# A change to a kernel

A Trainium2 kernel in raw Bass. Each change is traced through the code before it is run; then its result is given, and at the end why.

## The inputs

From the reference program:

~~~python
kernel_name = 'mk_conv_preact_d4_conv_nchw1024_r2_3c9fa2'
~~~

The reference program's inputs, by name, type and shape:

~~~text
x: float32 [8, 512, 32, 32]
L0_conv_conv_w: float32 [512, 537]
L0_conv_conv_b: float32 [512]
L1_conv_in_proj_w: float32 [1536, 512]
L1_conv_in_proj_b: float32 [1536]
L1_conv_dw_w: float32 [512, 1, 3]
L1_conv_dw_b: float32 [512]
L1_conv_dbc_w: float32 [34, 512]
L1_conv_dbc_b: float32 [34]
L1_conv_A_log: float32 [2, 8]
L1_conv_Dparam: float32 [2]
L1_conv_mobius: float32 [2, 4]
L1_conv_out_proj_w: float32 [512, 512]
L1_conv_out_proj_b: float32 [512]
L2_conv_weight: float32 [512, 512]
L2_conv_bias: float32 [512, 1]
L3_conv_weight: float32 [512, 512]
L3_conv_bias: float32 [512, 1]
~~~

## The kernel

This version passes the check below. Parts that the changes do not touch are left out, as marked.

~~~python
from contextlib import ExitStack
import numpy as np
import concourse.bass as bass
from concourse import mybir
F32, F16, I32 = mybir.dt.float32, mybir.dt.float16, mybir.dt.int32
ALU, ACT, AX = mybir.AluOpType, mybir.ActivationFunctionType, mybir.AxisListType
P = 128
B, C, H, W = 8, 512, 32, 32
N = H * W
KC = C // P
HALF = 512
NT = N // P
S, HEADS = 8, 2
DH = C // HEADS
J = 1 + 2 * S
ROW = DH + J
G = 16
T8 = 8
TAPS = 25
ROWS_T = P // W
# ... lines 21 to 26 stand in the diff
    v = np.arange(P)
    parts = {}
    parts["ident"] = np.eye(P)
    parts["upto"] = v[:, None] <= v[None, :]
# ... lines 31 to 35 left out
    parts["ones"] = np.ones((P, P))
    blocks = [(s, size) for size in (128, 64, 32, 16) for s in range(0, P, size)]
    left, right = np.zeros((P, HEADS, G)), np.zeros((P, HEADS, G))
    keep = np.ones((P, HEADS))
# ... lines 40 to 52 left out
    n = np.arange(N).reshape(NT, P).T
    y, x = n // W, n % W
    inside = np.zeros((P, NT, 5, 5))
    for r in range(5):
        for c in range(5):
            inside[:, :, r, c] = ((y + r - 2 >= 0) & (y + r - 2 < H) & (x + c - 2 >= 0) & (x + c - 2 < W))
    parts["inside"] = inside
    step = np.arange(W - 1, dtype=np.float32) / np.float32(W - 1)
# ... lines 61 to 70 left out
def build(nc, d):
    at, packed = constants()
    with ExitStack() as ctx:
        def sb(name, shape, dt=F32):
            return ctx.enter_context(nc.sbuf_tensor(name, shape, dt))
        def sem(name):
            return ctx.enter_context(nc.semaphore(name))
        w_hi = {"L0": sb("w0_hi", [P, KC, C], F16), "in": sb("win_hi", [P, KC, 3 * C], F16),
                "L2": sb("w2_hi", [P, KC, C], F16), "L3": sb("w3_hi", [P, KC, C], F16)}
        w_lo = {"L0": sb("w0_lo", [P, KC, C], F16), "in": sb("win_lo", [P, KC, 3 * C], F16),
                "L2": sb("w2_lo", [P, KC, C], F16), "L3": sb("w3_lo", [P, KC, C], F16)}
        w_corr = sb("w_corr", [P, C], F16)
        w_out = sb("w_out", [P, KC, C])
        w_dbc = sb("w_dbc", [P, KC, HEADS * J])
        cst = sb("cst", [P, packed.shape[1]])
        def const(name):
            o, n = at[name]
            return cst[:, o:o + n]
        ident, upto, after, same8, after8 = map(const, ("ident", "upto", "after", "same8", "after8"))
        x = sb("x", [P, KC, N])
        x_next = sb("x_next", [P, KC, N])
        even = sb("even", [P, KC * N + 16])
        odd = sb("odd", [P, KC * N])
        gate = sb("gate", [P, KC, N])
        res = sb("res", [P, KC, N])
        rows = sb("rows", [P, HEADS * NT * ROW])
        work = sb("work", [P, 2 * N])
        work2 = sb("work2", [P, 7 * DH])
        arg8 = sb("arg8", [P, NT * T8, S])
        mvc = sb("mvc", [P, NT, T8, S])
        mv = sb("mv", [P, 2, NT, G])
        mv8 = sb("mv8", [P, NT, T8])
        md8 = sb("md8", [P, NT * T8])[:, :]
        gam = sb("gam", [P, NT])
        sm = sb("sm", [P, 8, 16])
        bn = sb("bn", [P, KC, 2, 6])
        st = sb("st", [P, KC, 6])
        bn_next = sb("bn_next", [P, KC, 2, 6])
        st_next = sb("st_next", [P, KC, 6])
        minus_half = sb("minus_half", [P, 1])[:, :]
        par = sb("par", [P, 64])
        corr = sb("corr", [P, 2 * HALF], F16)
# ... lines 113 to 119 stand in the diff
        even_hi, even_lo = pair(even)
        odd_hi, odd_lo = pair(odd)
        conv_in = even[:, 0:KC * (N + 2)].rearrange("p (b n) -> p b n", b=KC)
        conv_out = res[:, 2:4, :]
        yscan = even[:, 0:KC * N].rearrange("p (h c d) -> p h c d", h=HEADS, c=NT)
        rows4 = rows[:, :].rearrange("p (h t r) -> p h t r", h=HEADS, t=NT)
# ... lines 126 to 133 stand in the diff
        pfac, qfac, pT, qT = (xn[:, a * N:(a + 1) * N] for a in range(4))
        mmat = work[:, 0:N]
        diag = work[:, N:2 * N]
        normed = work[:, :].rearrange("p (b n) -> p b n", b=4)
        tmp = work2[:, 0:3 * HALF].rearrange("p (b n) -> p b n", b=3)
        hst = work2[:, :].rearrange("p (c d) -> p c d", c=7)
        bdbc_sb = sb("bdbc_sb", [P, HEADS * J])
        ps = [ctx.enter_context(nc.psum_tensor(f"bank{i}", [P, HALF], F32)) for i in range(8)]
        gn_ps = ps[7][:, 0:2]
        first_ps = ps[7][:, 0:2 * KC]
        gram_ps = lambda t: ps[t // 2][:, (t % 2) * WIN:(t % 2 + 1) * WIN]
        tok_banks = ((4, 5), (6, 3))
        yt_banks = ((3, 4), (5, 6), (3, 4), (5, 6))
        dh_bank = lambda c: 5 + (c // 2) % 2
        bank_of = ([4, 5, 6, 0, 1, 2, 3, 4] + [0, 1, 2, 3, 5, 6, 4, 0] + [1, 2] * 8
# ... lines 149 to 154 stand in the diff
        B0, BIN, BCONV, BOUT, BL2, BL3, TAP, WMAX, SCL, INV = 0, 4, 16, 20, 24, 28, 32, 44, 48, 52
        WI = {"L0": 0, "in": 1, "L2": 2, "L3": 3}
        names = """w_in_L0 w_in_in w_in_L2 w_in_L3 w_hi_L0 w_hi_in w_hi_L2 w_hi_L3 w_lo_L0 w_lo_in w_lo_rest
# ... lines 158 to 164 stand in the diff
            yt_mm y_gate y_res silu2 half_in""".split()
        s = {n: sem(n) for n in names}
# ... lines 167 to 174 stand in the diff
                   fac_mv=8, fac_mm=2 * HEADS, fac_arg=3 * HEADS, fac_exp=3 * HEADS, fac_gam=HEADS, fac_pq=2 * HEADS,
                   fac_8=5 * HEADS, fac_diag=HEADS, fac_tp=4 * HEADS, fac_ptq=4 * HEADS, mm_m=2 * HEADS,
                   m_ev=2 * HEADS, dh_mm=4 * HEADS, h_st=7 * HEADS, y_mm=4 * HEADS, y_ev=4 * HEADS,
                   y_out0=16, y_out1=16, y_in0=16 * NT, y_in1=16 * NT, yt_mm=KC, y_gate=2 * KC, y_res=2 * KC, silu2=8)
# ... lines 179 to 181 left out
        def wait(eng, name, i, n):
            if n or name in primed:
                eng.wait_ge(s[name], i * per[name] + n + primed.get(name, 0))
# ... lines 185 to 189 left out
        def add(eng, i, u, src, base):
# ... lines 191 to 194 left out
            c = slice(half * HALF, (half + 1) * HALF)
            eng.tensor_tensor(x[:, o, c], src[:, o, c], tmp[:, u % 3, :], ALU.add).then_inc(s[added(u)[0]], 1)
# ... lines 197 to 211 left out
        score_rows = (odd[:, KC * C:KC * C + HEADS * N], xn[:, 0:HEADS * N])
        cmp_room = (rows[:, 0:N + 2 * P], xn[:, HEADS * N:(HEADS + 1) * N + 2 * P])
        score_col = md8[:, 0:HEADS * NT]
        counts = sm[:, 0:3, :]
        mob = sb("mob", [P, 40])
        rank_sum = sb("rank_sum", [P, HEADS * NT])
        wmax = sb("wmax", [P, 17])
        @block.sync
        def _(eng):
            def weights(name):
                src, n = wsrc[name]
# ... lines 223 to 228 stand in the diff
            for k in range(KC):
                eng.dma_start(x_next[:, k, :], d["x"][0, k * P:(k + 1) * P, :]).then_inc(s["x_in"], 16)
            weights("in")
            weights("L2")
            weights("L3")
            eng.dma_start(w_dbc[:, :, :], d["wdbct"].rearrange("(k p) o -> p k o", p=P)).then_inc(s["par_in"], 16)
# ... lines 235 to 244 stand in the diff
                if first:
                    for u in (3, 7):
                        wait(eng, added(u)[0], i, added(u)[1])
                    eng.dma_start(score_rows[1], d_score.rearrange("p q -> (p q)").unsqueeze(0).broadcast_to([P, HEADS * N])).then_inc(s["score_in"], 16)
# ... lines 249 to 254 left out
                if not last:
                    wait(eng, "y_mm", i, 4 * HEADS)
                    for k in range(KC):
                        eng.dma_start(x_next[:, k, :], d["x"][bass.ds(i + 1, 1), k * P:(k + 1) * P, :].rearrange("a p n -> (a p) n")).then_inc(s["x_in"], 16)
                for k in range(KC):
                    wait(eng, added(28 + k)[0], i, added(28 + k)[1])
                    eng.dma_start(d["out"][bass.ds(i, 1), k * P:(k + 1) * P, :].rearrange("a p n -> (a p) n"), x[:, k, :]).then_inc(s["x_out"], 16)
            image(0, False)
            with eng.Fori(1, B - 1) as i:
                image(i, False)
            image(B - 1, True)
            eng.wait_ge(s["x_out"], B * per["x_out"] + primed["x_out"])
        @block.gpsimd
# ... lines 268 to 273 stand in the diff
                for k in range(KC):
                    wait(eng, "gn_var", i, 4 * (g - 1) + k + 1)
                    eng.tensor_tensor(st[:, k, 4:5], st[:, k, 3:4], minus_half, ALU.pow).then_inc(s["gn_rstd"], 1)
            def first_rstd(i):
                wait(eng, "first_step", i, 4)
                eng.tensor_tensor(st_next[:, :, 4], st_next[:, :, 3], minus_half.broadcast_to([P, KC]), ALU.pow).then_inc(s["first_rstd"], 1)
            first_rstd(0)
            def image(i, last):
                first = isinstance(i, int) and i == 0
                eng.memset(gram[:, :, 0:2], 0.0).then_inc(s["gram_pad"], 1)
                eng.memset(gram[:, :, 2 + WIN:PITCH], 0.0).then_inc(s["gram_pad"], 1)
                eng.memset(gram[:, 0, 2:2 + 64], 0.0).then_inc(s["gram_pad"], 1)
                eng.memset(gram[:, NT - 1, 2 + WIN - 64:2 + WIN], 0.0).then_inc(s["gram_pad"], 1)
# ... lines 287 to 294 stand in the diff
                        eng.tensor_tensor(w_lo["in"][:, k, :], v, w_hi["in"][:, k, :], ALU.subtract).then_inc(s["w_lo_in"], 1)
                for u in range(4):
                    add(eng, i, u, x_next, 0)
                rstd(i, 1)
                wait(eng, "gemm_done", i, 8)
                eng.nop(nofuse=True)
                eng.memset(conv_in[:, :, 0:N + 2:N + 1], 0.0).then_inc(s["conv_pad"], 1)
# ... lines 302 to 304 left out
                for h in range(HEADS):
                    if first:
                        eng.wait_ge(s["p_rank"], h + 1)
                        eng.nop(nofuse=True)
                    for t in range(NT):
                        eng.indirect_dma_start(d_scan[h], bass.IndirectOffsetOnAxis(ap=rank[:, h, t:t + 1], axis=0),
                                               rows4[:, h, t, :], None).then_inc(s[f"scattered{h}"], 16)
                def diagonal(h):
                    wait(eng, "fac_8", i, 5 * h + 5)
                    wait(eng, "m_ev", i, 2 * h)
                    eng.tensor_tensor(diag.rearrange("p (c b t) -> p c b t", c=NT, t=T8),
                                      md8[:, :].rearrange("p (c t) -> p c t", c=NT).unsqueeze(2).broadcast_to([P, NT, 16, T8]),
                                      const("block16").unsqueeze(1).unsqueeze(3).broadcast_to([P, NT, 16, T8]),
                                      ALU.mult).then_inc(s["fac_diag"], 1)
                def gather(h):
# ... lines 320 to 322 left out
                    for t in range(NT):
                        eng.indirect_dma_start(ytok[h][:, t, :], None, d_y[h],
                                               bass.IndirectOffsetOnAxis(ap=rank[:, h, t:t + 1], axis=0)).then_inc(s[f"y_in{h}"], 16)
# ... lines 326 to 329 left out
                for u in range(8, 12):
                    add(eng, i, u, x, 32)
                rstd(i, 2)
                for u in range(16, 20):
                    add(eng, i, u, x, 40)
# ... lines 335 to 337 left out
                for u in range(24, 32):
                    add(eng, i, u, x, 48)
# ... lines 340 to 344 left out
        def _(eng):
            act = eng.activation
            eng.dma_start(cst[:, :], d["cst"]).then_inc(s["cst_in"], 16)
            eng.dma_start(mob[:, 0:8], d["mob"].broadcast_to([P, 8])).then_inc(s["mob_in"], 16)
# ... lines 349 to 352 left out
            eng.dma_start(bdbc_sb[:, :], d["bdbc"].broadcast_to([P, HEADS * J])).then_inc(s["par_in"], 16)
            eng.dma_start(mob[:, 24:40], d["alog"].broadcast_to([P, 16])).then_inc(s["a_in"], 16)
            eng.dma_start(par[:, 56:58], d["dpar"].broadcast_to([P, 2])).then_inc(s["a_in"], 16)
            for h in range(HEADS):
                eng.dma_start(par[32 * h:32 * h + 8, 58:59], d["alog_col"][h]).then_inc(s["a_in"], 16)
            eng.wait_ge(s["p_abcd"], 3)
# ... lines 359 to 372 stand in the diff
                act(par[32 * h:32 * h + 8, 59:60], par[32 * h:32 * h + 8, 58:59], ACT.Exp).then_inc(s["a_exp"], 1)
            eng.wait_ge(s["par_in"], 16 * 10)
            def hi(i, g, n, src):
                half, k = divmod(n, KC)
                c = slice(half * HALF, (half + 1) * HALF)
# ... lines 378 to 389 left out
            def evac_res(i, u, base, bias, inv, func):
# ... lines 391 to 395 left out
                act(tmp[:, u % 3, :], ps[bank][:, :], func, bias=par[:, bias + o:bias + o + 1],
# ... lines 397 to 399 left out
            def evac_unit(i, q):
                part, half, o = in_unit_at(q)
                wait(eng, "gemm_done", i, 8 + q + 1)
                c = slice(half * HALF, (half + 1) * HALF)
                if part == 0:
                    dst = conv_in[:, o, 1 + half * HALF:1 + (half + 1) * HALF]
# ... lines 406 to 408 left out
                act(dst, ps[bank_of[8 + q]][:, :], ACT.Silu, bias=par[:, col:col + 1], scale=inv("in")).then_inc(s["gemm_evac"], 1)
# ... lines 410 to 414 left out
            def late_weights():
                eng.wait_ge(s["w_scl"], 8)
                for n, (k, v) in enumerate(wchunks["in"]):
                    act(v, v, ACT.Copy, scale=scale("in")).then_inc(s["w_sc_in"], 1)
                    eng.wait_ge(s["w_sc_in"], n + 1)
                    act(w_hi["in"][:, k, :], v, ACT.Copy).then_inc(s["w_hi_in"], 1)
                for name in ("L2", "L3"):
                    for k, v in wchunks[name]:
                        act(w_hi[name][:, k, :], v, ACT.Copy, scale=scale(name)).then_inc(s["w_hi_" + name], 1)
            def evacs(i, u0, base, bias, scale, func):
                for u in range(8):
                    evac_res(i, u0 + u, base, bias, scale, func)
                    if u >= 5:
                        hi(i, u0 // 8 + 1, u - 5, x)
                for n in range(3, 8):
# ... lines 430 to 438 stand in the diff
                    wait(eng, "corr_t", i, half + 1)
                    act(corr[0:96, half * HALF:(half + 1) * HALF], ps[7][0:96, :], ACT.Copy).then_inc(s["corr_cp"], 1)
                evacs(i, 0, 0, B0, inv("L0"), ACT.Relu)
# ... lines 442 to 463 left out
                for h in range(HEADS):
                    wait(eng, "fac_mm", i, 2 * h + 2)
                    act(gam[32 * h:32 * h + 8, :], ps[7][32 * h:32 * h + 8, 320:328], ACT.Exp,
# ... lines 467 to 471 left out
                    for half in range(2):
                        wait(eng, "fac_tp", i, 4 * h + half + 1)
                        act(pT[:, half * HALF:(half + 1) * HALF], ps[3 + half][:, :], ACT.Copy,
                            scale=const("keep")[:, h:h + 1]).then_inc(s["fac_ptq"], 1)
                    for half in range(2):
                        wait(eng, "fac_tp", i, 4 * h + half + 3)
                        act(qT[:, half * HALF:(half + 1) * HALF], ps[5 + half][:, :], ACT.Copy).then_inc(s["fac_ptq"], 1)
                    filler(1 + h)
                    for j in range(4):
                        wait(eng, "y_mm", i, 4 * h + j + 1)
                        act(yscan[:, h, 2 * j:2 * j + 2, :], ps[3 + j % 2][:, :].rearrange("p (c d) -> p c d", c=2),
                            ACT.Copy).then_inc(s["y_ev"], 1)
# ... lines 484 to 497 left out
            def tok_evac(i, k):
                wait(eng, "tok_mm", i, k + 1)
                for half in range(2):
                    ins = act(rows4[:, k // 2, 4 * half:4 * half + 4, (k % 2) * P:(k % 2) * P + P],
                              ps[tok_banks[k % 2][half]][:, :].rearrange("p (t c) -> p t c", t=4), ACT.Copy)
# ... lines 503 to 508 left out
        def _(eng):
            TT, TS, STT = eng.tensor_tensor, eng.tensor_scalar, eng.scalar_tensor_tensor
# ... lines 511 to 513 left out
            TT(mob[:, 16:18], m[:, :, 0], m[:, :, 3], ALU.mult).then_inc(s["p_abcd"], 1)
            TT(mob[:, 18:20], m[:, :, 1], m[:, :, 2], ALU.mult).then_inc(s["p_abcd"], 1)
            eng.wait_ge(s["p_abcd"], 2)
            c = 1
            TT(mob[:, 16:18], mob[:, 16:18], mob[:, 18:20], ALU.subtract).then_inc(s["p_score"], 1)
            eng.wait_ge(s["p_score"], 1)
            STT(mob[:, 18:20], mob[:, 16:18], -1.0, mob[:, 16:18], ALU.mult, ALU.max).then_inc(s["p_score"], 1)
            eng.wait_ge(s["p_score"], 2)
            TS(mob[:, 18:20], mob[:, 18:20], 0.001, None, ALU.max).then_inc(s["p_abcd"], 1)
# ... lines 523 to 526 left out
            for h in range(HEADS):
                TS(mob[:, 8 + 4 * h:12 + 4 * h], mob[:, 4 * h:4 * h + 4], mob[:, 22 + h:23 + h], None, ALU.mult).then_inc(s["p_score"], 1)
# ... lines 529 to 562 left out
            def scales(first, n, rnd):
                eng.wait_ge(s["w_maxt"], rnd + 1)
                eng.tensor_reduce(par[0:n, 62:63], ps[7][0:n, 0:P], AX.X, ALU.max).then_inc(s["w_maxr"], 1)
                eng.wait_ge(s["w_maxr"], 2 * rnd + 1)
                TS(par[0:n, WMAX:WMAX + n], ident[0:n, 0:n], par[0:n, 62:63], None, ALU.mult).then_inc(s["w_maxr"], 1)
# ... lines 568 to 570 left out
                eng.tensor_copy(par[:, SCL + first:SCL + first + n], ps[7][:, 0:n]).then_inc(s["w_scl"], 1)
                eng.wait_ge(s["w_scl"], 4 * rnd + 1)
                TS(scl, scl, 0x7F800000, None, ALU.bitwise_and).then_inc(s["w_scl"], 1)
                eng.wait_ge(s["w_scl"], 4 * rnd + 2)
                TS(invs, scl, float(14 << 23), float(-(13 << 23)), ALU.max, ALU.add).then_inc(s["w_scl"], 1)
                eng.wait_ge(s["w_scl"], 4 * rnd + 3)
                TS(scl, invs, -1.0, float(254 << 23), ALU.mult, ALU.add).then_inc(s["w_scl"], 1)
# ... lines 578 to 593 left out
            def gn_stats(i, g, k, half, src):
# ... lines 595 to 600 left out
                eng.bn_stats(b[:, k, half, :], src[:, k, half * HALF:(half + 1) * HALF]).then_inc(s[raw], 1)
            def gn_a(i, g, k, src):
# ... lines 603 to 609 left out
                STT(st[:, k, 1:2], st[:, k, 0:1], st[:, k, 0:1], st[:, k, 1:2],
                    ALU.mult, ALU.add).then_inc(s["gn_stat" if g else "first_stat"], 1)
            def gn_b(i, g, k):
                q = 4 * (g - 1) + k
                wait(eng, "gn_sum", i, q + 1)
# ... lines 615 to 619 left out
                TS(st[:, k, 3:4], st[:, k, 2:3], -1.0, EPS, ALU.mult, ALU.add).then_inc(s["gn_var"], 1)
            def gn_c(i, g, n, src):
# ... lines 622 to 632 left out
                TS(normed[:, n % 4, :], src[:, k, half * HALF:(half + 1) * HALF], st[:, k, 4:5], st[:, k, 5:6],
                   ALU.mult, ALU.add).then_inc(s["gn_norm"], 1)
            def gn_d(i, g, n):
# ... lines 636 to 640 left out
                TT(los[:, k, c], normed[:, n % 4, :], his[:, k, c], ALU.subtract).then_inc(s["gn_split"], 1)
# ... lines 642 to 674 left out
            def first_variance(i):
                mean, second, square, var = (st_next[:, :, j] for j in range(4))
# ... lines 677 to 679 left out
                TT(square, mean, mean, ALU.mult).then_inc(s["first_step"], 1)
                wait(eng, "first_step", i, 2)
                TT(square, second, square, ALU.subtract).then_inc(s["first_step"], 1)
                wait(eng, "first_step", i, 3)
                TS(var, square, EPS, None, ALU.add).then_inc(s["first_step"], 1)
            def first_norm(i):
                wait(eng, "first_rstd", i, 1)
                STT(st_next[:, :, 5], st_next[:, :, 0], -1.0, st_next[:, :, 4], ALU.mult, ALU.mult).then_inc(s["first_bias"], 1)
# ... lines 688 to 706 left out
            def late_lows():
# ... lines 708 to 711 left out
                TS(amat[:, :, :], amat[:, :, :], -1.0, None, ALU.mult).then_inc(s["a_neg"], 1)
                TS(par[0:8, 60:61], par[0:8, 59:60], -1.0, None, ALU.mult).then_inc(s["a_neg"], 1)
                TS(par[32:40, 60:61], par[32:40, 59:60], -1.0, None, ALU.mult).then_inc(s["a_neg"], 1)
                for h in range(HEADS):
                    TS(deq8[:, h, :], const("eq8"), par[:, 56 + h:57 + h], None, ALU.mult).then_inc(s["a_neg"], 1)
            def count_ranks(h):
# ... lines 718 to 721 left out
                eng.wait_ge(s["score_in"], 16 * (h + 1))
                cmp_row = cmp_room[h][:, 0:N].rearrange("p (n t) -> p n t", t=NT)
                cmp_tile = cmp_room[h][:, N:].rearrange("p (b n) -> p b n", b=2)
                row_scores = score_rows[h].rearrange("p (n q) -> p n q", q=HEADS * NT)
                for t in range(NT):
# ... lines 727 to 731 left out
                    STT(cmp_tile[:, 0, :], tile, own, after, ALU.is_equal, ALU.mult).then_inc(s["p_count"], 1)
                    c += 1
                    for a, (start, n, op) in enumerate(((NT * h, t, ALU.is_le), (q + 1, NT - 1 - t, ALU.is_lt))):
                        if n > 0:
                            others = row_scores[:, :, start:start + n]
                            TS(cmp_row[:, :, start % NT:start % NT + n], others, own, 0.0, op, ALU.add,
# ... lines 738 to 740 left out
                    STT(cmp_tile[:, 1, :], tile, own, cmp_tile[:, 0, :], ALU.is_lt, ALU.add).then_inc(s["p_count"], 1)
                    c += 1
                    eng.wait_ge(s["p_count"], c)
                    eng.tensor_reduce(counts[:, 2, q:q + 1], cmp_tile[:, 1, :], AX.X, ALU.add).then_inc(s["p_count"], 1)
                    c += 1
                eng.wait_ge(s["p_count"], c)
                own = rank_sum[:, NT * h:NT * h + NT]
                eng.tensor_reduce(own, counts[:, :, NT * h:NT * h + NT].rearrange("p a q -> p q a"), AX.X, ALU.add).then_inc(s["p_count"], 1)
                assert c + 1 == CMP_STEPS * (h + 1)
                eng.wait_ge(s["p_count"], c + 1)
# ... lines 751 to 779 stand in the diff
                    TT(corr[32:64, c], ps[7][32:64, :], corr[32:64, c], ALU.subtract).then_inc(s["corr_lo"], 1)
                if first:
                    count_ranks(0)
                adds_norm(i, 0, x_next, 0)
                for k in range(KC):
# ... lines 785 to 790 left out
                    TS(dst, src[:, 1:N + 1], w[1], par[:, BCONV + k:BCONV + k + 1], ALU.mult, ALU.add).then_inc(s["conv_mac"], 1)
                    wait(eng, "conv_mac", i, 3 * k + 1)
                    STT(dst, src[:, 0:N], w[0], dst, ALU.mult, ALU.add).then_inc(s["conv_mac"], 1)
                    wait(eng, "conv_mac", i, 3 * k + 2)
                    STT(dst, src[:, 2:N + 2], w[2], dst, ALU.mult, ALU.add).then_inc(s["conv_mac"], 1)
                wait(eng, "dbc_mm", i, 1)
                dbc = rows4[:, :, :, DH:ROW]
                for h in range(HEADS):
                    ins = TT(rows4[:, h, :, DH:ROW], ps[0][:, 0:NT * HEADS * J].rearrange("p (t h j) -> p h t j", t=NT, h=HEADS)[:, h],
                             bdbc_sb[:, h * J:(h + 1) * J].unsqueeze(1).broadcast_to([P, NT, J]), ALU.add)
# ... lines 801 to 804 left out
                STT(v(3), z, -1.0, z, ALU.mult, ALU.max).then_inc(s["sp_dve"], 1)
                wait(eng, "sp_act", i, 1)
                TS(v(5), v(4), 1.0, None, ALU.add).then_inc(s["sp_dve"], 1)
                wait(eng, "sp_dve", i, 2)
                TS(v(7), v(5), -1.0, None, ALU.add).then_inc(s["sp_dve"], 1)
                wait(eng, "sp_dve", i, 3)
                TS(v(3), v(7), 0.0, None, ALU.is_equal).then_inc(s["sp_dve"], 1)
                wait(eng, "sp_dve", i, 4)
                wait(eng, "sp_act", i, 2)
                TT(v(7), v(7), v(3), ALU.add).then_inc(s["sp_dve"], 1)
                TT(v(6), v(6), v(3), ALU.add).then_inc(s["sp_dve"], 1)
                wait(eng, "sp_dve", i, 6)
                eng.reciprocal(v(5), v(7)).then_inc(s["sp_dve"], 1)
                TT(v(6), v(6), v(4), ALU.mult).then_inc(s["sp_dve"], 1)
                wait(eng, "sp_dve", i, 8)
                TT(v(6), v(6), v(5), ALU.mult).then_inc(s["sp_dve"], 1)
                wait(eng, "sp_dve", i, 9)
                STT(z, z, 0.0, v(6), ALU.max, ALU.add).then_inc(s["sp_dve"], 1)
                wait(eng, "sp_dve", i, 10)
                for h in range(HEADS):
                    ins = TT(rows4[:, h, :, DH + 1:DH + 1 + S], rows4[:, h, :, DH + 1:DH + 1 + S],
                             rows4[:, h, :, DH].unsqueeze(2).broadcast_to([P, NT, S]), ALU.mult)
                ins.then_inc(s["row_ready"], 1)
                if first:
# ... lines 829 to 831 left out
                for k in range(KC):
                    wait(eng, "yt_mm", i, k + 1)
                    wait(eng, "silu2", i, 8)
                    wait(eng, "gemm_evac", i, 32)
                    for half in range(2):
                        c = slice(half * HALF, (half + 1) * HALF)
                        TT(gate[:, k, c], ps[yt_banks[k][half]][:, :], gate[:, k, c], ALU.mult).then_inc(s["y_gate"], 1)
                        wait(eng, "y_gate", i, 2 * k + half + 1)
                        TT(gate[:, k, c], gate[:, k, c], res[:, k, c], ALU.add).then_inc(s["y_res"], 1)
# ... lines 841 to 847 left out
            def scan_vec(i, h):
# ... lines 849 to 852 left out
                dtg = dt.unsqueeze(2).broadcast_to([P, NT, G])
                left = const("left").rearrange("p (h g) -> p h g", h=HEADS)[:, h]
                right = const("right").rearrange("p (h g) -> p h g", h=HEADS)[:, h]
                TT(mv[:, 0], dtg, left.unsqueeze(1).broadcast_to([P, NT, G]), ALU.mult).then_inc(s["fac_mv"], 1)
                TT(mv[:, 1], dtg, right.unsqueeze(1).broadcast_to([P, NT, G]), ALU.mult).then_inc(s["fac_mv"], 1)
                TT(mv8[:, :, :], dt.unsqueeze(2).broadcast_to([P, NT, T8]),
                   const("within8").unsqueeze(1).broadcast_to([P, NT, T8]), ALU.mult).then_inc(s["fac_mv"], 1)
                TT(mvc[:, :, :, :], cst_c.unsqueeze(2).broadcast_to([P, NT, T8, S]),
                   const("eq8").unsqueeze(1).unsqueeze(3).broadcast_to([P, NT, T8, S]), ALU.mult).then_inc(s["fac_mv"], 1)
# ... lines 862 to 865 left out
                for n, (dst, lo, cols) in enumerate(((pfac, 0, P), (qfac, P, P), (arg8[:, :, :].rearrange("p a s -> p (a s)"), 2 * P, 64))):
                    TT(dst.rearrange("p (c s) -> p c s", s=S), ps[7][:, lo:lo + cols].unsqueeze(2).broadcast_to([P, cols, S]),
                       a.broadcast_to([P, cols, S]), ALU.mult).then_inc(s["fac_arg"], 1)
# ... lines 869 to 871 left out
                TT(p4, p4, wgt.unsqueeze(2).broadcast_to([P, NT, G, S]), ALU.mult).then_inc(s["fac_pq"], 1)
                wait(eng, "fac_exp", i, 3 * h + 2)
                TT(q4, q4, cst_c.unsqueeze(2).broadcast_to([P, NT, G, S]), ALU.mult).then_inc(s["fac_pq"], 1)
                wait(eng, "fac_exp", i, 3 * h + 3)
                a8 = arg8[:, :, :].rearrange("p (c t) s -> p c t s", c=NT)
                TT(arg8[:, :, :], ps[0][:, :].rearrange("p (a s) -> p a s", s=S), arg8[:, :, :], ALU.mult).then_inc(s["fac_8"], 1)
                wait(eng, "fac_8", i, 5 * h + 1)
                TT(a8, a8, wgt.unsqueeze(2).broadcast_to([P, NT, T8, S]), ALU.mult).then_inc(s["fac_8"], 1)
                wait(eng, "fac_8", i, 5 * h + 2)
                wait(eng, "fac_diag", i, h)
                eng.tensor_reduce(md8[:, :], arg8[:, :, :], AX.X, ALU.add).then_inc(s["fac_8"], 1)
                wait(eng, "fac_8", i, 5 * h + 3)
                m8 = md8[:, :].rearrange("p (c t) -> p c t", c=NT)
                TT(m8, m8, const("within8").unsqueeze(1).broadcast_to([P, NT, T8]), ALU.mult).then_inc(s["fac_8"], 1)
                wait(eng, "fac_8", i, 5 * h + 4)
                TT(m8, m8, deq8[:, h, :].unsqueeze(1).broadcast_to([P, NT, T8]), ALU.add).then_inc(s["fac_8"], 1)
                hp = slice(32 * h, 32 * h + 8)
                for c in range(NT - 1):
                    wait(eng, "dh_mm", i, 4 * h + c // 2 + 1)
                    inc = ps[dh_bank(c)][hp, (c % 2) * DH:(c % 2 + 1) * DH]
                    if c == 0:
                        eng.tensor_copy(hst[hp, 0, :], inc).then_inc(s["h_st"], 1)
                    else:
                        wait(eng, "h_st", i, 7 * h + c)
                        STT(hst[hp, c, :], hst[hp, c - 1, :], gam[hp, c:c + 1], inc, ALU.mult, ALU.add).then_inc(s["h_st"], 1)
                wait(eng, "fac_diag", i, h + 1)
                for half in range(2):
                    wait(eng, "mm_m", i, 2 * h + half + 1)
                    c = slice(half * HALF, (half + 1) * HALF)
                    TT(mmat[:, c], ps[3 + half][:, :], diag[:, c], ALU.add).then_inc(s["m_ev"], 1)
# ... lines 902 to 906 left out
        def _(eng):
            def mm(out, lhsT, rhs, start, stop, **kw):
                return eng.matmul(out, lhsT, rhs, start=start, stop=stop, skip_group_check=True, **kw)
            eng.wait_ge(s["cst_in"], 16)
            def exchange(rnd, n):
                eng.wait_ge(s["w_maxc"], rnd + 1)
                eng.transpose(ps[7][0:n, 0:P], par[:, WMAX:WMAX + n], ident).then_inc(s["w_maxt"], 1)
                eng.wait_ge(s["w_maxr"], 2 * rnd + 2)
                mm(ps[7][:, 0:n], const("ones")[0:n, :], par[0:n, WMAX:WMAX + n], True, True).then_inc(s["w_maxb"], 1)
            exchange(0, 1)
            eng.wait_ge(s["w_scl"], 1)
            def gn_sum(i, g, k):
                wait(eng, "gn_stat", i, 4 * (g - 1) + k + 1)
                if k:
                    wait(eng, "gn_got", i, 4 * (g - 1) + k)
                if g == 2 and k == 0:
                    wait(eng, "gemm_evac", i, 36)
                mm(gn_ps, const("group_mean"), st[:, k, 0:2], True, True).then_inc(s["gn_sum"], 1)
            def first_sum(i):
                wait(eng, "first_stat", i, KC)
                mm(first_ps.rearrange("p (k a) -> p k a", k=KC), const("group_mean"), st_next[:, :, 0:2], True, True).then_inc(s["first_sum"], 1)
            def passes(wname, his, los, o, half, k, bank, start, stop):
                c = slice(half * HALF, (half + 1) * HALF)
                oc = slice(o * P, (o + 1) * P)
                a = ((w_hi[wname], his), (w_hi[wname], los), (w_lo[wname], his))
                for n, (w, v) in enumerate(a):
                    ins = mm(ps[bank][:, :], w[:, k, oc], v[:, k, c], start and n == 0, stop and n == 2)
                return ins
            def behind(i, g, base, ready, part, others=None):
                for k in range(KC):
                    ready(k)
                    for u in range(4):
# ... lines 939 to 943 left out
                        if g is not None and (u, k) == (0, 0):
                            gn_sum(i, g, 2)
                        if g is not None and (u, k) == (0, 1):
                            gn_sum(i, g, 3)
# ... lines 948 to 950 left out
            def image(i, last):
                first = isinstance(i, int) and i == 0
                wait(eng, "gn_split", i, 8)
                for t in range(NT):
                    a, z = (64 if t == 0 else 0), (WIN - 64 if t == NT - 1 else WIN)
                    tok, win = slice(t * P, (t + 1) * P), slice(t * P - 64 + a, t * P - 64 + z)
                    for k in range(KC):
# ... lines 958 to 965 stand in the diff
                    for k in chunks:
                        passes("L0", even_hi, even_lo, o, half, k, bank_of[u], k == 0, False)
                def corr_part(u):
# ... lines 969 to 1005 stand in the diff
                    return passes("in", odd_hi, odd_lo, col, half, k, bank_of[8 + q], k == 0, k == KC - 1)
                def in_unit(q):
                    wait(eng, "gemm_evac", i, bank_free[8 + q])
# ... lines 1009 to 1020 left out
                def tokens(k):
# ... lines 1022 to 1026 left out
                    for t in range(NT):
                        lhsT = conv_out[:, k % 2, t * P:(t + 1) * P]
                        ins = mm(ps[0][:, t * HEADS * J:(t + 1) * HEADS * J], lhsT, w_dbc[:, k, :],
# ... lines 1030 to 1032 left out
                    for t in range(NT):
                        ins = eng.transpose(ps[tok_banks[k % 2][t // 4]][:, (t % 4) * P:(t % 4 + 1) * P],
                                            conv_out[:, k % 2, t * P:(t + 1) * P], ident)
# ... lines 1036 to 1040 left out
                for h in range(HEADS):
                    wait(eng, "fac_mv", i, 4 * h + 4)
                    r = rows4[:, h]
                    offl = const("off_left").rearrange("p (h g) -> p h g", h=HEADS)[:, h].unsqueeze(1).broadcast_to([P, NT, G])
                    offr = const("off_right").rearrange("p (h g) -> p h g", h=HEADS)[:, h].unsqueeze(1).broadcast_to([P, NT, G])
                    b7 = ps[7]
                    v3 = lambda t: t.rearrange("p (c g) -> p c g", c=NT)
                    mm(v3(b7[:, 0:P]), after, mv[:, 0], True, False)
                    mm(v3(b7[:, 0:P]), ident, offl, False, True)
                    mm(v3(b7[:, P:2 * P]), upto, mv[:, 1], True, False)
                    mm(v3(b7[:, P:2 * P]), ident, offr, False, True)
                    mm(b7[:, 2 * P:2 * P + 64].rearrange("p (c t) -> p c t", c=NT), after8, mv8[:, :, :], True, True)
                    mm(b7[0:40, 320:328], const("ones")[:, 0:40], r[:, :, DH], True, True).then_inc(s["fac_mm"], 1)
# ... lines 1054 to 1057 left out
                    mm(ps[0][:, :].rearrange("p (c t s) -> p c t s", c=NT, t=T8).rearrange("p c t s -> p (c t s)"), same8,
# ... lines 1059 to 1065 left out
                    for a, f in enumerate((pfac, qfac)):
                        wait(eng, "fac_pq", i, 2 * h + a + 1)
                        for c in range(NT):
                            ins = eng.transpose(ps[3 + 2 * a + c // 4][:, (c % 4) * P:(c % 4 + 1) * P],
                                                f[:, c * P:(c + 1) * P], ident)
                            if c % 4 == 3:
                                ins.then_inc(s["fac_tp"], 1)
                    for half in range(2):
                        wait(eng, "fac_ptq", i, 4 * h + (3 if half == 0 else 4))
                        for c in range(4 * half, 4 * half + 4):
                            ins = mm(ps[3 + half][:, (c % 4) * P:(c % 4 + 1) * P], pT[:, c * P:(c + 1) * P],
# ... lines 1077 to 1079 left out
                    for c in range(NT - 1):
                        if c >= 4 and c % 2 == 0:
                            wait(eng, "h_st", i, 7 * h + c - 2)
                        ins = mm(ps[dh_bank(c)][32 * h:32 * h + 8, (c % 2) * DH:(c % 2 + 1) * DH],
# ... lines 1084 to 1099 left out
                def y_chunk(k):
# ... lines 1101 to 1110 left out
                    ins.then_inc(s["yt_mm"], 1)
# ... lines 1112 to 1183 left out
~~~

## The check

Each version is built for the chip and then run in the instruction-level simulator with its race detector on. The run must end, and the outputs must be finite and agree with the reference within bounds. A version can fail by a data race, a semaphore race, a deadlock, NaN or inf, wrong values, a read of memory that it has not written, or a refusal by the build. The simulator fills memory that was never written with NaN and refuses most reads of bytes that still belong to an earlier tile.

## Change 1, to the kernel above

~~~diff
--- before.py
+++ after.py
@@ -21,6 +21,7 @@
 WIN = 2 * P
 PITCH = WIN + 4
 EPS = 1e-5
+REACH = 2 * W + 2
 BIG = 1e20
 FAR_GROUP = (0, 4)
 def constants():
@@ -113,7 +114,9 @@
         rank = sb("rank", [P, HEADS, NT], I32)
         deq8 = sb("deq8", [P, HEADS, T8])
         amat = sb("amat", [P, HEADS, S])
-        gdiag = sb("gdiag", [P, 2, NT])
+        square = sb("square", [P, NT])[:, :]
+        norm_row = sb("norm_row", [NT, P])[:, :]
+        zero_pad = sb("zero_pad", [2, REACH])[:, :]
         def pair(t):
             v = t[:, 0:KC * N].bitcast(F16).rearrange("p (a k n) -> p a k n", a=2, k=KC)
             return v[:, 0], v[:, 1]
@@ -126,8 +129,10 @@
         ytok = [rows[:, h * NT * ROW:h * NT * ROW + NT * DH].rearrange("p (t d) -> p t d", t=NT)
                 for h in range(HEADS)]
         gram = rows[:, 0:NT * PITCH].rearrange("p (t w) -> p t w", t=NT)
-        rnorm = rows[:, NT * PITCH:NT * PITCH + N + 2 * 64]
-        rdiag = rows[:, NT * PITCH + N + 128:NT * PITCH + 2 * N + 128].rearrange("p (t k) -> p t k", t=NT)
+        near = rows[:, NT * PITCH:NT * (PITCH + 2 * REACH + 1)].rearrange("p (t j) -> p t j", t=NT)
+        near_shifts = bass.AP(near.tensor, near.offset, [list(near.ap[0]), [2 * REACH + 1, NT], [W, 5], [1, 5]])
+        factors = rows[:, NT * (PITCH + 2 * REACH + 1):NT * (PITCH + 2 * REACH + 1) + 2 * NT * TAPS] \
+            .rearrange("p (a t k) -> p a t k", a=2, t=NT)
         corr_tok = work2[:, 3 * HALF:3 * HALF + NT * TAPS].rearrange("p (t k) -> p t k", t=NT)
         corr3 = work[:, N:N + NT * 96].rearrange("p (t a k) -> p t a k", t=NT, a=3)
         xn = x_next[:, :, :].rearrange("p k n -> p (k n)")
@@ -149,6 +154,7 @@
                    + [0, 1, 2, 7, 3, 4, 5, 6] + [0, 1, 2, 3, 4, 5, 6, 0] + [1, 2, 3, 4, 5, 6, 0, 1])
         bank_free = [max([p + 1 for p in range(n) if bank_of[p] == bank_of[n]], default=0) for n in range(56)]
         d_gram = nc.dram_tensor("d_gram", (NT, P, PITCH), F32, kind="Internal").ap()
+        d_norm = nc.dram_tensor("d_norm", (1, N + 2 * REACH), F32, kind="Internal").ap()
         d_scan = [nc.dram_tensor(f"d_scan{h}", (N, ROW), F32, kind="Internal").ap() for h in range(HEADS)]
         d_score = nc.dram_tensor("d_score", (P, HEADS * NT), F32, kind="Internal").ap()
         d_y = [nc.dram_tensor(f"d_y{h}", (N, DH), F32, kind="Internal").ap() for h in range(HEADS)]
@@ -158,7 +164,7 @@
             w_sc_in w_max w_maxc w_maxt w_maxr w_maxb w_scl w_corrz mob_in par_in cst_in score_out score_in
             p_abcd p_sqrt p_count p_zero a_neg p_score p_rank a_in a_exp
             x_in x_out gn_raw first_raw first_stat first_sum first_step first_rstd first_bias gn_stat gn_sum gn_got gn_var gn_neg gn_rstd gn_bias gn_hi gn_norm gn_split
-            gram_mm gram_d gram_pow gram_r gram_rd gram_rb gram_row gram_ev gram_pad gram_out gram_in corr_msk corr_t corr_cp corr_lo
+            pad_zero pad_out gram_mm gram_d norm_t norm_max norm_pow norm_out norm_in norm_m gram_ev gram_pad gram_out gram_in corr_msk corr_t corr_cp corr_lo
             gemm_done gemm_evac res_pool res_dve
             conv_pad conv_mac conv_act tok_mm tok_ev dbc_mm sp_z sp_dve sp_act row_ready scattered0 scattered1 scanrows0 scanrows1
             fac_mv fac_mm fac_arg fac_exp fac_gam fac_pq fac_8 fac_diag fac_tp fac_ptq mm_m m_ev dh_mm h_st y_mm y_ev y_out0 y_out1 y_in0 y_in1
@@ -167,8 +173,8 @@
         per = dict(x_in=16 * KC, x_out=16 * KC, gn_raw=36, first_raw=12, first_stat=4, first_sum=1, first_step=4, first_rstd=1, first_bias=1,
                    gn_stat=12, gn_sum=12, gn_got=12, gn_var=12, gn_neg=12, gn_rstd=12,
                    gn_bias=12, gn_hi=32, gn_norm=32, gn_split=32,
-                   gram_mm=NT, gram_d=NT, gram_pow=1, gram_r=1, gram_rd=1, gram_rb=2, gram_row=2, gram_ev=NT,
-                   gram_pad=5, gram_out=16, gram_in=16 * NT, corr_msk=1, corr_t=2, corr_cp=2, corr_lo=2,
+                   gram_mm=NT, gram_d=NT, norm_t=1, norm_max=1, norm_pow=1, norm_out=16, norm_in=16, norm_m=2, gram_ev=NT,
+                   gram_pad=5, gram_out=16 * NT // 2, gram_in=16 * NT, corr_msk=1, corr_t=2, corr_cp=2, corr_lo=2,
                    gemm_done=56, gemm_evac=56, res_pool=20, res_dve=12,
                    conv_pad=1, conv_mac=3 * KC, conv_act=KC, tok_mm=KC, tok_ev=KC, dbc_mm=1, sp_z=2,
                    sp_dve=10, sp_act=2, row_ready=1, scattered0=16 * NT, scattered1=16 * NT, scanrows0=16, scanrows1=16,
@@ -223,6 +229,9 @@
                 for k, v in wchunks[name]:
                     eng.dma_start(v, src[k * P:(k + 1) * P, :]).then_inc(s["w_in_" + name], 16)
             weights("L0")
+            eng.wait_ge(s["pad_zero"], 1)
+            eng.dma_start(bass.AP(d_norm.tensor, d_norm.offset, [[N + REACH, 2], [1, REACH]]), zero_pad).then_inc(s["pad_out"], 16)
+            eng.wait_ge(s["pad_out"], 16)
             eng.wait_ge(s["w_corrz"], 1)
             for r in range(3):
                 eng.dma_start(corr_stage[32 * r:32 * r + TAPS, :], d["wct"]).then_inc(s["w_in_L0"], 16)
@@ -235,10 +244,16 @@
             eng.dma_start(w_out[:, :, :], d["woutt"].rearrange("(k p) o -> p k o", p=P)).then_inc(s["par_in"], 16)
             def image(i, last):
                 first = isinstance(i, int) and i == 0
-                wait(eng, "gram_ev", i, NT)
                 wait(eng, "gram_pad", i, 5)
-                eng.dma_start(d_gram.rearrange("t p w -> p t w"), gram).then_inc(s["gram_out"], 16)
-                wait(eng, "gram_out", i, 16)
+                for t in range(0, NT, 2):
+                    wait(eng, "gram_ev", i, t + 2)
+                    eng.dma_start(d_gram[t:t + 2].rearrange("t p w -> p t w"), gram[:, t:t + 2, :]).then_inc(s["gram_out"], 16)
+                wait(eng, "norm_pow", i, 1)
+                eng.dma_start(d_norm[0, REACH:REACH + N].rearrange("(t p) -> t p", t=NT), norm_row).then_inc(s["norm_out"], 16)
+                wait(eng, "norm_out", i, 16)
+                around = bass.AP(d_norm.tensor, d_norm.offset, [[1, P], [P, NT], [1, 2 * REACH + 1]])
+                eng.dma_start(near, around).then_inc(s["norm_in"], 16)
+                wait(eng, "gram_out", i, 16 * NT // 2)
                 for t in range(NT):
                     band = bass.AP(d_gram.tensor, d_gram.offset + t * P * PITCH, [[PITCH + 1, P], [W, 5], [1, 5]])
                     eng.dma_start(corr_tok[:, t, :].rearrange("p (r c) -> p r c", r=5), band).then_inc(s["gram_in"], 16)
@@ -268,6 +283,7 @@
         def _(eng):
             eng.sem_inc(s["x_out"], primed["x_out"])
             eng.memset(corr_stage, 0.0).then_inc(s["w_corrz"], 1)
+            eng.memset(zero_pad, 0.0).then_inc(s["pad_zero"], 1)
             eng.memset(minus_half, -0.5).then_inc(s["half_in"], 1)
             eng.wait_ge(s["half_in"], 1)
             def rstd(i, g):
@@ -287,8 +303,8 @@
                 wait(eng, "gn_split", i, 8)
                 eng.nop(nofuse=True)
                 eng.memset(corr3[:, :, :, TAPS:], 0.0).then_inc(s["gram_pad"], 1)
-                wait(eng, "gram_r", i, 1)
-                eng.tensor_tensor(gdiag[:, 0, :], gdiag[:, 1, :], minus_half.broadcast_to([P, NT]), ALU.pow).then_inc(s["gram_pow"], 1)
+                wait(eng, "norm_max", i, 1)
+                eng.tensor_tensor(norm_row, norm_row, minus_half[0:NT].broadcast_to([NT, P]), ALU.pow).then_inc(s["norm_pow"], 1)
                 if first:
                     for n, (k, v) in enumerate(wchunks["in"]):
                         eng.wait_ge(s["w_hi_in"], n + 1)
@@ -359,14 +375,14 @@
             act(mob[:, 20:22], mob[:, 18:20], ACT.Sqrt).then_inc(s["p_sqrt"], 1)
             eng.wait_ge(s["p_score"], SCORES)
             eng.dma_start(d_score, score_col).then_inc(s["score_out"], 16)
-            eng.wait_ge(s["score_out"], 16)
-            eng.dma_start(score_rows[0], d_score.rearrange("p q -> (p q)").unsqueeze(0).broadcast_to([P, HEADS * N])).then_inc(s["score_in"], 16)
             scale = lambda name: par[:, SCL + WI[name]:SCL + WI[name] + 1]
             eng.wait_ge(s["w_scl"], 4)
             for k, v in wchunks["L0"]:
                 act(w_hi["L0"][:, k, :], v, ACT.Copy, scale=scale("L0")).then_inc(s["w_hi_L0"], 1)
             for r in range(3):
                 act(w_corr[32 * r:32 * r + 32, :], corr_stage[32 * r:32 * r + 32, :], ACT.Copy, scale=par[32 * r:32 * r + 32, SCL:SCL + 1]).then_inc(s["w_hi_L0"], 1)
+            eng.wait_ge(s["score_out"], 16)
+            eng.dma_start(score_rows[0], d_score.rearrange("p q -> (p q)").unsqueeze(0).broadcast_to([P, HEADS * N])).then_inc(s["score_in"], 16)
             eng.wait_ge(s["a_in"], 64)
             act(amat[:, :, :].rearrange("p h s -> p (h s)"), mob[:, 24:40], ACT.Exp).then_inc(s["a_exp"], 1)
             for h in range(HEADS):
@@ -430,9 +446,6 @@
                     hi(i, u0 // 8 + 1, n, x)
             def image(i, last):
                 first = isinstance(i, int) and i == 0
-                for half in range(2):
-                    wait(eng, "gram_rb", i, half + 1)
-                    act(rnorm[:, 64 + half * HALF:64 + (half + 1) * HALF], ps[7][:, :], ACT.Copy).then_inc(s["gram_row"], 1)
                 if first:
                     late_weights()
                 for half in range(2):
@@ -751,29 +764,33 @@
                 eng.tensor_copy(rank[:, h, :], own).then_inc(s["p_rank"], 1)
             def image(i, last):
                 first = isinstance(i, int) and i == 0
+                def diagonal_of(t):
+                    wait(eng, "gram_ev", i, t + 1)
+                    eng.tensor_tensor_reduce(work[:, t * P:(t + 1) * P], gram[:, t, 2 + 64:2 + 64 + P], ident, 1.0, 0.0,
+                                             ALU.mult, ALU.add, square[:, t:t + 1]).then_inc(s["gram_d"], 1)
+                for t in range(NT):
+                    a, z = (64 if t == 0 else 0), (WIN - 64 if t == NT - 1 else WIN)
+                    wait(eng, "gram_mm", i, (t | 1) + 1)
+                    eng.tensor_copy(gram[:, t, 2 + a:2 + z], gram_ps(t)[:, a:z]).then_inc(s["gram_ev"], 1)
+                    if t:
+                        diagonal_of(t - 1)
+                diagonal_of(NT - 1)
+                wait(eng, "norm_t", i, 1)
+                TS(norm_row, ps[7][0:NT, 0:P], 1e-24, None, ALU.max).then_inc(s["norm_max"], 1)
                 if first:
                     late_scales()
-                for t in range(NT):
-                    wait(eng, "gram_mm", i, (t | 1) + 1)
-                    eng.tensor_tensor_reduce(work[:, t * P:(t + 1) * P], gram_ps(t)[:, 64:64 + P], ident, 1.0, 0.0,
-                                             ALU.mult, ALU.add, gdiag[:, 0, t:t + 1]).then_inc(s["gram_d"], 1)
-                wait(eng, "gram_d", i, NT)
-                TS(gdiag[:, 1, :], gdiag[:, 0, :], 1e-24, None, ALU.max).then_inc(s["gram_r"], 1)
-                wait(eng, "gram_pow", i, 1)
-                wait(eng, "yt_mm", i, 0)
-                TT(rdiag, ident.unsqueeze(1).broadcast_to([P, NT, P]),
-                   gdiag[:, 0, :].unsqueeze(2).broadcast_to([P, NT, P]), ALU.mult).then_inc(s["gram_rd"], 1)
-                wait(eng, "gram_row", i, 2)
-                for t in range(NT):
-                    a, z = (64 if t == 0 else 0), (WIN - 64 if t == NT - 1 else WIN)
-                    STT(gram[:, t, 2 + a:2 + z], gram_ps(t)[:, a:z], gdiag[:, 0, t:t + 1],
-                        rnorm[:, t * P + a:t * P + z], ALU.mult, ALU.mult).then_inc(s["gram_ev"], 1)
-                if first:
                     late_lows()
+                wait(eng, "norm_in", i, 16)
+                TT(factors[:, 0].rearrange("p t (r c) -> p t r c", r=5),
+                   near_shifts,
+                   const("inside").rearrange("p (t r c) -> p t r c", t=NT, r=5), ALU.mult).then_inc(s["norm_m"], 1)
+                wait(eng, "norm_m", i, 1)
+                TT(factors[:, 1], factors[:, 0], near[:, :, REACH:REACH + 1].broadcast_to([P, NT, TAPS]),
+                   ALU.mult).then_inc(s["norm_m"], 1)
+                wait(eng, "norm_m", i, 2)
                 wait(eng, "gram_in", i, 16 * NT)
                 TT(corr3[:, :, :, 0:TAPS], corr_tok.unsqueeze(2).broadcast_to([P, NT, 3, TAPS]),
-                   const("inside").rearrange("p (t k) -> p t k", t=NT).unsqueeze(2).broadcast_to([P, NT, 3, TAPS]),
-                   ALU.mult).then_inc(s["corr_msk"], 1)
+                   factors[:, 1].unsqueeze(2).broadcast_to([P, NT, 3, TAPS]), ALU.mult).then_inc(s["corr_msk"], 1)
                 for half in range(2):
                     wait(eng, "corr_cp", i, half + 1)
                     c = slice(half * HALF, (half + 1) * HALF)
@@ -958,8 +975,6 @@
                         for n, (l, r) in enumerate(((even_hi, even_hi), (even_hi, even_lo), (even_lo, even_hi))):
                             ins = mm(gram_ps(t)[:, a:z], l[:, k, tok], r[:, k, win], k == 0 and n == 0, k == KC - 1 and n == 2)
                     ins.then_inc(s["gram_mm"], 1)
-                if first:
-                    exchange(1, 3)
                 eng.wait_ge(s["w_lo_L0"], KC + 1)
                 def main(u, chunks=range(KC)):
                     half, o = divmod(u, KC)
@@ -969,37 +984,44 @@
                     half, o = divmod(u, KC)
                     mm(ps[bank_of[u]][:, :], w_corr[0:96, o * P:(o + 1) * P], corr[0:96, half * HALF:(half + 1) * HALF],
                        False, True).then_inc(s["gemm_done"], 1)
-                main(0)
-                main(1)
-                wait(eng, "gram_rd", i, 1)
-                for half in range(2):
-                    wait(eng, "gram_row", i, half)
-                    mm(ps[7][:, :], const("ones"), rdiag[:, 4 * half:4 * half + 4, :].rearrange("p t k -> p (t k)"),
-                       True, True).then_inc(s["gram_rb"], 1)
-                main(2)
-                wait(eng, "gram_ev", i, NT)
-                for u in (3, 4, 5, 6):
-                    main(u)
-                wait(eng, "corr_msk", i, 1)
-                wait(eng, "gram_pad", i, 5)
-                wait(eng, "gram_row", i, 2)
-                for half in range(2):
-                    wait(eng, "corr_lo", i, half)
+                def shifts_to_rows(half):
                     for t in range(4):
                         ins = eng.transpose(ps[7][0:96, t * P:(t + 1) * P],
                                             corr3[:, 4 * half + t].rearrange("p a k -> p (a k)"), ident)
                     ins.then_inc(s["corr_t"], 1)
-                for u in (0, 1, 2, 3):
+                main(0, (0, 1))
+                wait(eng, "gram_d", i, NT)
+                eng.transpose(ps[7][0:NT, 0:P], square, ident).then_inc(s["norm_t"], 1)
+                main(0, (2, 3))
+                main(1)
+                if first:
+                    wait(eng, "norm_max", i, 1)
+                    exchange(1, 3)
+                main(2)
+                wait(eng, "gram_ev", i, NT)
+                main(3)
+                wait(eng, "norm_max", i, 1)
+                wait(eng, "corr_msk", i, 1)
+                wait(eng, "gram_pad", i, 5)
+                shifts_to_rows(0)
+                main(4)
+                wait(eng, "corr_lo", i, 1)
+                for u in range(4):
                     corr_part(u)
+                shifts_to_rows(1)
+                main(5)
                 wait(eng, "corr_lo", i, 2)
-                for u in (4, 5, 6):
-                    corr_part(u)
+                corr_part(4)
+                corr_part(5)
+                main(6, (0,))
+                gn_sum(i, 1, 0)
+                main(6, (1, 2, 3))
+                corr_part(6)
                 wait(eng, "gemm_evac", i, bank_free[7])
-                main(7, (0, 1))
-                gn_sum(i, 1, 0)
-                main(7, (2, 3))
+                main(7, (0,))
+                gn_sum(i, 1, 1)
+                main(7, (1, 2, 3))
                 corr_part(7)
-                gn_sum(i, 1, 1)
                 def in_part(q, k):
                     part, half, o = in_unit_at(q)
                     col = (0, 2, 1)[part] * KC + o
~~~

### Trace

1. The hunks in order.
- `REACH = 66` is added. `gdiag` goes; `square` [128,8], `norm_row` [8,128] and `zero_pad` [2,66] come.
- In `rows`, `rnorm` and `rdiag` give way to `near`, `near_shifts` and `factors`.
- DRAM gains `d_norm` (1,1156). Five gram semaphores go and eight arrive; `gram_out` per image becomes 64.
- sync writes the `d_norm` pads, sends gram in four DMAs, then does the norm write and the `near` load.
- gpsimd gains the `zero_pad` memset and a pow on `norm_row`.
- ACT issues the score load later and loses the `rnorm` copies.
- DVE copies gram, takes its diagonal, and builds the factors. `late_scales` moves behind `norm_max`, and `wait(eng, "yt_mm", i, 0)` is gone.
- PE gains the norm transpose. `exchange(1, 3)`, the corr halves and `gn_sum` 0 and 1 move.

2. Are the new views inside their buffers? `rows` has 2*8*273 = 4368 words. Gram takes 8*260 = 2080, `near` 8*133 = 1064 up to 3144, and `factors` 400 up to 3544. SBUF growth is 32+512+264-64 = 744 bytes. A total cannot be formed because `cst`'s width is left out; the visible buffers come to about 200,000 bytes against about 212,800.

3. `d_norm` addressing. The pads cover 0..65 and, with step N+REACH = 1090, 1090..1155. The middle covers 66..1089. `around` reaches at most 127+896+132 = 1155. Every byte is written: pads after `pad_zero` and closed by `pad_out` 16, middle closed by `norm_out` 16, both before `near` is loaded. No unwritten read remains.

4. Is the index mapping right? near[p,t,j] holds token 128t+p+j-66. `near_shifts` uses j = 32r+c, which is token shift (r-2)*32+(c-2). The last is 4*32+4 = 132, inside 133. Own norm is j = 66 = `REACH`. The band AP reads gram column p+32r+c, and column 2 is window start 128t-64, so the shift agrees. The old product gram*rn(n)*rn(m)*inside is formed now as factors*corr_tok. Out-of-image taps multiply finite values by zero.

5. Gram evacuation. For t=0, a=64 and columns 66..257 are written, with 2..65 zeroed by gpsimd. For t=7, z=192 and columns 2..193 are written. The diagonal reads 66..193, which is written in both cases. `diagonal_of(t-1)` waits `gram_ev` t and follows that copy. The copy of tile t waits `gram_mm` (t|1)+1: t=0 waits 2, t=5 waits 6, t=7 waits 8, so PE has finished both windows of bank t//2. `main(3)`, the first reuse of bank 0, waits `gram_ev` 8. No bank is shared at once.

6. Counts. `gram_out`: t=0,2,4,6 give 4*16 = 64, and 16*NT//2 = 64. Several DMAs share the semaphore, which the Trainium skill's DMA page warns about for intermediate values, but only the full 64 is waited for. `norm_m` is 2 per image; `norm_in`, `norm_out` 16; `norm_t`, `norm_max`, `norm_pow` 1. All agree with `per`.

7. Does losing the `yt_mm` wait expose `ytok`? The next image's gram copies write over `rows`. In the preceding image DVE itself ran `wait(eng, "yt_mm", i, k + 1)` for k = 0..3, hence all four, before its gate products. The new `near` DMA follows `norm_pow`, which follows `norm_max` on DVE. Closed by those waits.

8. Reuse between images. `norm_row` is rewritten by DVE at image i+1; DVE waited `norm_in` i, and sync issued that load only after `norm_out` i. `d_norm` is rewritten after `norm_pow` i+1, also behind DVE's `norm_in` i wait. `d_gram` is rewritten behind `gram_ev` i+1, behind DVE's `gram_in` i wait. `square` is rewritten after DVE saw `norm_t` i. `near` and `factors` are overwritten later by ACT token copies, which depend on DVE conv work issued after `corr_msk`.

9. Bank 7. The norm transpose writes [0:8,0:128]; DVE reads it into `norm_row`. In image 0 PE waits `norm_max` before `exchange(1, 3)`; in others before `shifts_to_rows(0)`. The exchange's result is read by DVE in `late_scales`, before `corr_msk`, which PE awaits. `shifts_to_rows(1)` follows `corr_lo` 1, so ACT's copy and DVE's subtraction of half 0 are complete. `gn_sum(i, 1, 0)` follows `corr_lo` 2. The four corr parts 0..3 need only half 0; 4 and 5 follow `corr_lo` 2.

10. Is there a cycle in image 0? DVE waits `norm_t`, needing `gram_d` 8 and PE past `w_lo_L0` >= 5. Then DVE enters `late_scales`; PE completes `main(1)`, sees `norm_max`, and runs the exchange. `w_scl` reaches 8, ACT runs `late_weights`, gpsimd and `late_lows` proceed, and `corr_msk` follows. ACT no longer needs anything from PE before `late_weights`. The producer of `w_lo_L0` is in left-out lines; the printed ACT code makes `w_hi_L0` already after `w_scl` 4, so nothing printed ties it to `late_scales`.

11. Can the earlier `gn_sum` calls hang? `gn_sum(i, 1, 0)` now precedes `corr_part(6)`. Channel block 0 needs units 0 and 4, both issued. ACT's printed order is evac 5, `hi` 0, evac 6, and `hi` 1 precedes evac 7. The waits in `hi` are left out, but if it consumes normalised statistics of its k, `gn_stat` 1 already could not need unit 6, nor `gn_stat` 2 unit 7. Block 1 needs units 1 and 5. `main(7)` waits `gemm_evac` 1 for bank 4, and ACT can evacuate unit 0 after `corr_part(0)`. The sequence advances.

12. Start and legality. gpsimd issues the `zero_pad` memset before any blocking wait, so sync's `pad_zero` is met. ACT's score load is only later; DVE awaits `score_in` after corr work, and sync's second increment waits on added(7), issued by DVE after `count_ranks(0)`. The pow has SBUF operands on 8 partitions, and gpsimd touches no PSUM. The fp32 transpose has an [8,128] output. The factor multiply has three free dims. `first_variance` assigns its own local `square`.

13. Weighing: data order, counts, indexing and bank 7 all close on printed lines. The riskiest new access is DVE's copy into `rows` without the `yt_mm` wait, closed by the four `yt_mm` waits of the previous image. What is left is a possible hang through the unseen producers of `w_lo_L0` and the left-out waits in `hi`, which nothing printed supports. The forecast is that the version passes.

Verdict before the run: it passes the check (chance of passing: 85 in 100).

### Result

The version passed the check.

## Why change 1 passed

A near version deadlocked:

~~~text
DeadlockException: Deadlock detected!
simulate(): machine quiescent with 69 timeline(s) still parked — deadlock:
  core 0 I-1037: parked on SemWait { wait: SyncWait { sync_type: semaphore, id: 117, ant_name: Some("w_scl"), wait_mode: sem_ge_imm, wait_value: Some(8), wait_reg: None }, receive_overhead_ns: 8 }
  core 0 I-2373: parked on SemWait { wait: SyncWait { sync_type: semaphore, id: 156, ant_name: Some("norm_t"), wait_mode: sem_ge_imm, wait_value: Some(1), wait_reg: None }, receive_overhead_ns: 7 }
[cut]
~~~

From that version to this one:

~~~diff
--- before.py
+++ after.py
@@ -976,6 +976,4 @@
                             ins = mm(gram_ps(t)[:, a:z], l[:, k, tok], r[:, k, win], k == 0 and n == 0, k == KC - 1 and n == 2)
                     ins.then_inc(s["gram_mm"], 1)
-                if first:
-                    exchange(1, 3)
                 eng.wait_ge(s["w_lo_L0"], KC + 1)
                 def main(u, chunks=range(KC)):
@@ -997,4 +995,7 @@
                 main(0, (2, 3))
                 main(1)
+                if first:
+                    wait(eng, "norm_max", i, 1)
+                    exchange(1, 3)
                 main(2)
                 wait(eng, "gram_ev", i, NT)
~~~

The easiest place to break is image 0's three-way order among PE, DVE and the second scale exchange. DVE now runs `wait(eng, "norm_t", i, 1)`, makes `norm_max`, and only then enters `late_scales()`. `exchange(1, 3)` needs DVE in its middle: it runs `eng.wait_ge(s["w_maxr"], 2 * rnd + 2)`, which is 4 for round 1, and `scales` supplies those increments. So PE must issue the norm transpose before it enters the exchange. Here it does: `.then_inc(s["norm_t"], 1)` stands before `main(0, (2, 3))` and `main(1)`, and the exchange follows `wait(eng, "norm_max", i, 1)`.

The near version called `exchange(1, 3)` straight after the gram matmuls. PE could not finish it without DVE's `late_scales`, and DVE stood at `norm_t` >= 1, whose producer lay behind the exchange on PE. The message shows I-2373 parked on `norm_t` 1 and I-1037 on `w_scl` 8. They are likely DVE's norm wait and ACT's wait in `late_weights`. No entry for PE is among the printed lines; that PE stood inside `exchange(1, 3)` follows from the code.

The deciding rule is one of order: each engine issues its own stream in program order, so a wait must not stand ahead, on the same engine, of an instruction on which its producer depends. The added `norm_max` wait also keeps the exchange's bank 7 write behind DVE's read of the transposed norms.

On a chip. No chip run of this version is shown, and a pass in the simulator leaves that open.

The trace in hindsight. The forecast was right. Step 10 decided it: it put the norm transpose before the exchange and carried the chain on through `w_scl` 8 and `late_weights`. Step 9 gave the matching bank 7 order. Steps 10 and 11 rested on left-out lines for the producers of `w_lo_L0` and for the waits inside `hi`. The completed run settles those hang doubts for this program. Step 2 could not form a space total because `cst`'s width is left out, and the build settles that. Step 13 named the `rows` overwrite as the riskiest access, whereas the near version failed in the order that step 10 had closed.

To carry over. When a block that both engines must step through, such as `exchange` with `late_scales`, moves on one engine, check on the other that everything ahead of its half can be met by instructions issued before the block.
